# A change to a kernel

A Trainium2 kernel in raw Bass. Each change is traced through the code before it is run; then its result is given, and at the end why.

## The inputs

From the reference program:

~~~python
kernel_name = 'mk_gnn_preln_d2_gnn_r64_6a6c5a'
~~~

The reference program's inputs, by name, type and shape:

~~~text
x: float32 [100000, 48]
src: int32 [25000]
dst: int32 [25000]
edge_attr_40: float32 [25000, 40]
edge_type_8: int32 [25000]
edge_weight: float32 [25000]
edge_weight1: float32 [25000, 1]
node_type_119: int32 [100000]
node_vec: float32 [100000]
L0_gnn_W1: float32 [48, 40]
L0_gnn_b1: float32 [48]
L0_gnn_W2: float32 [48, 48]
L0_gnn_b2: float32 [48]
L0_gnn_emb: float32 [119, 32]
L0_gnn_adaptW: float32 [32, 32]
L0_gnn_gamma: float32 [48]
L0_gnn_beta: float32 [48]
L1_gnn_weight1: float32 [8, 48, 48]
L1_gnn_weight2: float32 [8, 48, 48]
L1_gnn_bias1: float32 [48]
L1_gnn_bias2: float32 [48]
~~~

## The kernel

This version passes the check below. Parts that the changes do not touch are left out, as marked.

~~~python
from contextlib import ExitStack
import concourse.bass as bass
from concourse import mybir
import numpy as np
F32 = mybir.dt.float32
I32 = mybir.dt.int32
BF16 = mybir.dt.bfloat16
ALU = mybir.AluOpType
ACT = mybir.ActivationFunctionType
AX_X = mybir.AxisListType.X
P = 128
N = 100000
E = 25000
H = 48
RAD = 40
NREL = 8
NTYPE = 119
GEMB = 32
CUTOFF = 6.0
EPS = 1e-5
TILES = 4
BE = TILES * P
NBLOCK = -(-E // BE)
COLS = NBLOCK * TILES
NR = 16
NP = NBLOCK * P * NR
NT = NP + TILES * P
NULL = N
assert NULL < NP
TW = H + 2
AW = H + 1
XW = 2 * AW
G = TILES + NR
LO = 2 * P
NHI = NP // LO
assert NHI * LO == NP
CW1 = NREL * H
KC = CW1 // P
OFF = -1.0e30
HALF = 64
PC = NR * H
HR = NR // 2
KEPT = PC + 2 * G
AHEAD = 34
ARRIVE = 8
LAG = 18
LAG1 = 4
AHEAD1 = 6
FIRST = 4
BEHIND = 2
STEPS = 14
PRERUN = FIRST + 2 * STEPS
T2S = 3
FILLS = 14
RUN = 788
assert NT * XW % (FILLS * RUN) == 0
SLOTS = 4
RES = 38
POOL_SET = 15
CONSTS = 8
LATE = 5
DRY = FILLS
def chunks_of(b):
    if b < DRY:
        return []
    left = NBLOCK - DRY
    return list(range((b - DRY) * NBLOCK // left, (b + 1 - DRY) * NBLOCK // left))
assert sum((chunks_of(b) for b in range(NBLOCK)), []) == list(range(NBLOCK))
assert max(len(chunks_of(b)) for b in range(NBLOCK)) == 2 and len(chunks_of(DRY)) == 1
def place(t):
    return sum(P * (u + 1) for u in range(t))
WIN = place(TILES)
def build(nc, table, both, xt_in_dram, xn_in_dram, types, edge_src, edge_dst, src_rows, dst_rows, edge_feat, dist, norm, rel,
          w1t, b1, w2b, embt, adaptt, gamma, beta, rw1, rb1, rw2, rb2, out):
    agg0 = nc.dram_tensor("agg0", [2 * NT, AW], F32).ap()
    agg1 = nc.dram_tensor("agg1", [NT, H], F32).ap()
    kept = nc.dram_tensor("kept", [NBLOCK, P, KEPT], F32).ap()
    x_mid = nc.dram_tensor("x_mid", [NBLOCK, P, PC], F32).ap()
    low = nc.dram_tensor("low", [NBLOCK, BE], BF16).ap()
# ... lines 80 to 85 left out
    with ExitStack() as ctx:
        def sb(name, shape, dt=F32):
            return ctx.enter_context(nc.sbuf_tensor(name, shape, dt))
        def sem(name):
            return ctx.enter_context(nc.semaphore(name))
        def ring_of(make, n, name, *args):
            return [make(f"{name}_{s}", *args) for s in range(n)]
        def pair_of(make, name, *args):
            return ring_of(make, 2, name, *args)
# ... lines 95 to 136 left out
        msg1_t = sb("msg1_t", [P, BE // 2])
        msg1 = sb("msg1", [P, TILES, H])
        ahead1 = sb("ahead1", [P, TILES])
        turned1 = sb("turned1", [P, TILES])
        once1 = ring_of(sb, LAG1, "once1", [P, TILES], I32)
        sums1 = ring_of(sb, LAG1, "sums1", [P, TILES, H])
        junk_l = t2[0][:, :, :].rearrange("p r w -> p (r w)")
        junk_q = t2[1][:, :, :].rearrange("p r w -> p (r w)")
        words = t2[2][:, :, :].rearrange("p r w -> p (r w)").bitcast(I32)
        types_in = words[:, 0:2 * NHI]
        src_in = words[0:NBLOCK, 2 * NHI:2 * NHI + BE]
        low_int = words[0:NBLOCK, 2 * NHI + BE:2 * NHI + 2 * BE]
        low_sb = kept_in[0][0:NBLOCK, 0:BE // 2].bitcast(BF16)
        with ExitStack() as stage_one:
            def sb1(name, shape, dt=F32):
                return stage_one.enter_context(nc.sbuf_tensor(name, shape, dt))
            centre = sb1("centre", [2 * H, 2 * H])
            iota_type = sb1("iota_type", [P, NTYPE])
            iota_hi = sb1("iota_hi", [P, NHI])
            iota_lo = sb1("iota_lo", [P, 2])
            bias_rows = sb1("bias_rows", [P, NR, H])
            half_pi = sb1("half_pi", [P, 1])
            w1t_sb = sb1("w1t_sb", [RAD, H])
            b1_sb = sb1("b1_sb", [P, 1])
            w2b_sb = sb1("w2b_sb", [P, H])
            embt_sb = sb1("embt_sb", [GEMB, NTYPE])
            adaptt_sb = sb1("adaptt_sb", [GEMB, GEMB])
            ada = sb1("ada", [GEMB, NTYPE])
            q_sb = sb1("q_sb", [NTYPE, NTYPE])
            dist_sb = sb1("dist_sb", [P, COLS])
            cw_a = sb1("cw_a", [P, COLS])
            cw_b = sb1("cw_b", [P, COLS])
            cw_all = sb1("cw_all", [P, COLS])
            key_all = sb1("key_all", [P, COLS], I32)
            turn0_all = sb1("turn0_all", [P, COLS])
            hi_int = sb1("hi_int", [P, COLS], I32)
            hi_all = sb1("hi_all", [P, COLS])
            zs_all = sb1("zs_all", [P, COLS])
            types_lo = sb1("types_lo", [P, 2, NHI], BF16)
            nodes = ring_of(sb1, AHEAD, "nodes", [P, TILES, TW])
            once = ring_of(sb1, LAG, "once", [P, TILES], I32)
            feat = pair_of(sb1, "feat", [RAD, BE])
            lows = pair_of(sb1, "lows", [P, BE], BF16)
            xt = pair_of(sb1, "xt", [P, NR // 2 * P])
            xn = pair_of(sb1, "xn", [P, HR * H])
            dsum = sb1("dsum", [P, HR])
            dc = pair_of(sb1, "dc", [P, HR, H])
            low_hot = sb1("low_hot", [P, 2, BE], BF16)
# ... lines 185 to 208 left out
        def x_rows(b):
            if b < NBLOCK - RES:
                return x2[b % 2][:, :, :]
            at = (NBLOCK - 1 - b) * NR
            return x_res[:, at:at + G, :]
# ... lines 214 to 223 left out
        def psum(name, shape):
            return ctx.enter_context(nc.psum_tensor(name, shape, F32))
        ps_t = psum("ps_t", [P, 512])
        ps_m = psum("ps_m", [P, 512])
        ps_qs = psum("ps_qs", [P, 2, 512])
        ps_q, ps_s = ps_qs[:, 0, :], ps_qs[:, 1, :]
        ps_flat = ps_qs[:, :, :].rearrange("p a n -> p (a n)")
        v = ps_flat[:, 0:G * H].rearrange("p (r h) -> p r h", h=H)
        ktot = ps_flat[:, G * H:G * H + G]
        yrstd = ps_flat[:, G * H + G:G * H + 2 * G]
        ps_sums1 = ps_m[:, BE // 2:BE // 2 + TILES * H]
        ps_k = pair_of(psum, "ps_k", [P, 2, 512])
        ps_c = ps_k[0]
        ps_l = [ps_k[1][:, a, 0:NHI] for a in range(2)]
        ps_h1 = ps_m[0:H, :]
        ps_gate = ps_s[:, BE // 2:BE // 2 + TILES * H]
        nodes_in = ring_of(sem, ARRIVE, "nodes_in")
        rows_in = pair_of(sem, "rows_in")
        feat_in = pair_of(sem, "feat_in")
        lows_in = pair_of(sem, "lows_in")
        xt_in = pair_of(sem, "xt_in")
        xn_in = pair_of(sem, "xn_in")
        kept_stored = pair_of(sem, "kept_stored")
        chunk_in = ring_of(sem, T2S, "chunk_in")
        ends_in = ring_of(sem, T2S, "ends_in")
        kept_got = ring_of(sem, T2S, "kept_got")
        x_stored = pair_of(sem, "x_stored")
        last_in = ring_of(sem, SLOTS, "last_in")
        out_stored = ring_of(sem, SLOTS, "out_stored")
        names = ("idx_in consts_in late_in kept_set types_in_done src_in_done rw1_in rb1_in wide_set agg1_set low_stored added0 added1 "
                 "pool_set vec_set act_set pe_set keys_set low_set "
                 "low_hot_done low_done zsel_done onehot_done turned_t_done onehot_t_done q_done logit_done "
                 "xsum_done ec_done ecsq_done var_e_done var_d_done std_done dstd_done c_done rl_done sqd_done "
                 "dsum_done dc_done rsum_done pc_done same_done turned_done once_done coef_done rstd_done coef_r_done hdst_done "
                 "h1_done gate_in_done gate_done glog_done raw_done msum_done msg_done weight_done sums_done "
                 "sums_copied "
                 "asum_done ac_done asq_done arl_done avar_done arsum_done astd_done apc_done "
                 "tot_done rtot_done ktot_done u_done y_done ysq_done yssq_done yvar_done ystd_done yrstd_done ynrm_done "
                 "ygam_done x2_done x2b_done stat_done cen_done sq_done evar_done estd_done erstd_done rel_done "
                 "h2_done h2t_done h2t_copied k0_done k1_done k2_done relu0_done relu1_done relu2_done m1_done m1_copied "
                 "m1t_done msg1_done same1_done turned1_done once1_done sums1_done sums1_copied "
                 "x_beta_done out_done").split()
        S = {n: sem(n) for n in names}
        def need(eng, semaphore, value):
            if value > 0:
                eng.wait_ge(semaphore, value)
        def uses(b, slots):
            return b // slots + 1
        blk = ctx.enter_context(nc.Block())
        @blk.sync
        def _(sp):
            def bc(a, n):
                return a.rearrange("(o n) -> o n", o=1).to_broadcast([P, n])
            def load_feat(b):
                need(sp, S["h1_done"], b - 1)
                sp.dma_start(feat[b % 2][:, :], edge_feat[b]).then_inc(feat_in[b % 2], 16)
            def load_rows(b):
                need(sp, S["same_done"], b - 1)
                sp.dma_start(rows[b % 2][:, :], src_rows[b:b + 1, :].to_broadcast([P, BE])).then_inc(rows_in[b % 2], 16)
            def load_lows(b):
                need(sp, S["low_hot_done"], b - 1)
                sp.dma_start(lows[b % 2][:, :], low[b:b + 1, :].to_broadcast([P, BE])).then_inc(lows_in[b % 2], 16)
            def load_xt(c):
                need(sp, S["c_done"], c - 1)
                need(sp, S["dc_done"], c - 1)
                sp.dma_start(xt[c % 2][0:2 * H, 0:HR // 2 * P], xt_in_dram[c]).then_inc(xt_in[c % 2], 16)
                sp.dma_start(xn[c % 2][:, :], xn_in_dram[c]).then_inc(xn_in[c % 2], 16)
            sp.dma_start(dst_all[:, :], edge_dst).then_inc(S["idx_in"], 16)
            sp.dma_start(src_in[:, :], src_rows).then_inc(S["src_in_done"], 16)
            sp.dma_start(src_all[:, :], edge_src).then_inc(S["idx_in"], 16)
            sp.dma_start(types_in[:, :], types).then_inc(S["types_in_done"], 16)
            load_rows(0)
            load_feat(0)
            sp.dma_start(adaptt_sb[:, :], adaptt).then_inc(S["consts_in"], 16)
            sp.dma_start(embt_sb[:, :], embt).then_inc(S["consts_in"], 16)
            sp.dma_start(dist_sb[:, :], dist).then_inc(S["consts_in"], 16)
            sp.dma_start(w1t_sb[:, :], w1t).then_inc(S["consts_in"], 16)
            for h in (0, HALF):
                sp.dma_start(b1_sb[h:h + H, :], b1.rearrange("(n o) -> n o", o=1)).then_inc(S["consts_in"], 16)
                sp.dma_start(w2b_sb[h:h + H + 1, :], w2b).then_inc(S["consts_in"], 16)
            sp.wait_ge(S["low_set"], 2)
            sp.dma_start(low, low_sb[:, :]).then_inc(S["low_stored"], 16)
            load_rows(1)
# ... lines 307 to 310 left out
            def load_late():
                sp.dma_start(gamma_b[:, :], bc(gamma, H)).then_inc(S["late_in"], 16)
                sp.dma_start(beta_b[:, :], bc(beta, H)).then_inc(S["late_in"], 16)
                sp.dma_start(rb2_b[:, :], bc(rb2, H)).then_inc(S["late_in"], 16)
                sp.dma_start(norm_all[:, :], norm).then_inc(S["late_in"], 16)
                sp.dma_start(rel_all[:, :], rel).then_inc(S["late_in"], 16)
            def load_weights():
                sp.wait_ge(S["pool_set"], POOL_SET + 6)
                for h in (0, HALF):
                    sp.dma_start(rw1_sb[h:h + H, :], rw1).then_inc(S["rw1_in"], 16)
                sp.dma_start(rw2_sb[:, :, 0:H], rw2.rearrange("(k p) h -> p k h", p=P)).then_inc(S["rw1_in"], 16)
                for r in range(NREL):
                    for h in (0, HALF):
                        sp.dma_start(rw1_sb[h + H + r:h + H + r + 1, r * H:(r + 1) * H],
                                     rb1.rearrange("(o n) -> o n", o=1)).then_inc(S["rb1_in"], 16)
                sp.wait_ge(S["vec_set"], 5)
                sp.dma_start(agg1[NP:NT, :].rearrange("(p r) w -> p (r w)", p=P),
                             bias_rows[:, 0:TILES, :].rearrange("p r w -> p (r w)")).then_inc(S["agg1_set"], 16)
            def store_kept(c):
                sp.wait_ge(S["kept_set"], 2)
                sp.wait_ge(S["dstd_done"], c + 1)
                sp.wait_ge(S["pc_done"], c + 1)
                sp.dma_start(kept[c], kept_out[c % 2][:, :]).then_inc(kept_stored[c % 2], 16)
# ... lines 334 to 361 left out
            def load_chunk(b):
                s = b % T2S
                need(sp, S["x2_done"], b - T2S + 1)
                sp.dma_start(t2[s][:, TILES:G, :].rearrange("p r w -> p (r w)"), wide_chunks[b]).then_inc(chunk_in[s], 16)
                sp.dma_start(kept_in[s][:, TILES * H:TILES * H + KEPT], kept[b]).then_inc(kept_got[s], 16)
            def load_rows1(b):
                need(sp, S["same1_done"], b - 1)
                sp.dma_start(rows[b % 2][:, :], dst_rows[b:b + 1, :].to_broadcast([P, BE])).then_inc(rows_in[b % 2], 16)
# ... lines 370 to 383 left out
            def load_mid(b):
                if b < NBLOCK - RES:
                    sp.dma_start(x_last[b % SLOTS][:, :], x_mid[b]).then_inc(last_in[b % SLOTS], 16)
            for b in range(SLOTS):
                load_mid(b)
            sp.wait_ge(S["added1"], 16 * COLS)
            for b in range(NBLOCK):
                s = b % SLOTS
# ... lines 392 to 398 left out
        def _(pool):
            def room(b):
                need(pool, S["hdst_done"], b - AHEAD + 1)
                need(pool, S["weight_done"], b - AHEAD + 1)
            def gather(b):
                room(b)
                for t in range(TILES):
                    gather_tile(b, t)
            def gather_tile(b, t):
                s = b % AHEAD
                c = b * TILES + t
                if t == 0:
                    need(pool, nodes_in[b % ARRIVE], 16 * TILES * (b // ARRIVE))
                pool.indirect_dma_start(nodes[s][:, t, :], None, table,
                                        bass.IndirectOffsetOnAxis(ap=dst_all[:, c:c + 1], axis=0)).then_inc(nodes_in[b % ARRIVE], 16)
            nc.gpsimd.memset(ident[:, :], 0.0).then_inc(S["pool_set"], 1)
            nc.gpsimd.memset(upto[:, :], 1.0).then_inc(S["pool_set"], 1)
            nc.gpsimd.memset(centre[:, :], -1.0 / H).then_inc(S["pool_set"], 1)
            nc.gpsimd.iota(iota_lo[:, :], pattern=[[P, 2]], base=0, channel_multiplier=1,
                           allow_small_or_imprecise_dtypes=True).then_inc(S["pool_set"], 1)
            pool.wait_ge(S["idx_in"], 32)
            gather(0)
            nc.gpsimd.iota(iota_hi[:, :], pattern=[[1, NHI]], base=0, channel_multiplier=0,
                           allow_small_or_imprecise_dtypes=True).then_inc(S["pool_set"], 1)
            nc.gpsimd.iota(iota_type[:, :], pattern=[[1, NTYPE]], base=0, channel_multiplier=0,
                           allow_small_or_imprecise_dtypes=True).then_inc(S["pool_set"], 1)
            nc.gpsimd.iota(iota_rel[:, :], pattern=[[1, NREL]], base=0, channel_multiplier=0,
                           allow_small_or_imprecise_dtypes=True).then_inc(S["pool_set"], 1)
            nc.gpsimd.iota(turn0_all[:, :], pattern=[[0, NBLOCK], [2 * P, TILES]], base=2 * NP + 1, channel_multiplier=2,
                           allow_small_or_imprecise_dtypes=True).then_inc(S["pool_set"], 1)
            nc.gpsimd.iota(turn1_all[:, :], pattern=[[0, NBLOCK], [P, TILES]], base=NP, channel_multiplier=1,
                           allow_small_or_imprecise_dtypes=True).then_inc(S["pool_set"], 1)
            nc.gpsimd.memset(gate_in[0][:, :], 1.0).then_inc(S["pool_set"], 1)
            nc.gpsimd.memset(gate_in[1][:, :], 1.0).then_inc(S["pool_set"], 1)
            nc.gpsimd.memset(half_pi[:, :], float(np.pi / 2)).then_inc(S["pool_set"], 1)
            nc.gpsimd.memset(eps[:, :], EPS).then_inc(S["pool_set"], 1)
            nc.gpsimd.memset(eps_sq[:, :], EPS * EPS).then_inc(S["pool_set"], 1)
            nc.gpsimd.memset(rw1_sb[:, :], OFF).then_inc(S["pool_set"], 1)
            pool.wait_ge(S["pool_set"], POOL_SET)
            nc.gpsimd.affine_select(out=ident[:, :], in_=ident[:, :], compare_op=ALU.not_equal, fill=1.0, base=0,
                                    pattern=[[-1, P]], channel_multiplier=1).then_inc(S["pool_set"], 1)
            nc.gpsimd.affine_select(out=upto[:, BE - P:BE], in_=upto[:, BE - P:BE], compare_op=ALU.is_ge, fill=0.0,
                                    base=0, pattern=[[-1, P]], channel_multiplier=1).then_inc(S["pool_set"], 1)
            nc.gpsimd.affine_select(out=centre[:, 0:H], in_=centre[:, 0:H], compare_op=ALU.is_ge, fill=0.0, base=H - 1,
                                    pattern=[[0, H]], channel_multiplier=-1).then_inc(S["pool_set"], 1)
            nc.gpsimd.affine_select(out=centre[:, H:2 * H], in_=centre[:, H:2 * H], compare_op=ALU.is_ge, fill=0.0, base=-H,
                                    pattern=[[0, H]], channel_multiplier=1).then_inc(S["pool_set"], 1)
            nc.gpsimd.memset(rw2_sb[:, :, :], 0.0).then_inc(S["pool_set"], 1)
            nc.gpsimd.memset(h2[:, :, :], 0.0).then_inc(S["pool_set"], 1)
            def add0(b, t):
                c = b * TILES + t
                if t == 0:
                    need(pool, S["added0"], 16 * c)
                pool.indirect_dma_start(agg0, bass.IndirectOffsetOnAxis(ap=once[b % LAG][:, t:t + 1], axis=0),
                                        sums[b % LAG][:, t, :], None, compute_op=ALU.add).then_inc(S["added0"], 16)
            for b in range(1, FIRST):
                gather(b)
# ... lines 456 to 461 left out
            for b in range(NBLOCK):
# ... lines 463 to 466 left out
                for c in range(PRERUN * TILES + BEHIND * b, PRERUN * TILES + BEHIND * (b + 1)):
                    if c < COLS:
                        if c % TILES == 0:
                            room(c // TILES)
                        gather_tile(c // TILES, c % TILES)
            pool.wait_ge(S["added0"], 16 * COLS)
            def gather_wide(b, t):
                c = b * TILES + t
                if t == 0:
                    need(pool, S["x2_done"], b - T2S + 1)
                pool.indirect_dma_start(t2[b % T2S][:, t, :], None, wide,
                                        bass.IndirectOffsetOnAxis(ap=src_all[:, c:c + 1], axis=0)).then_inc(ends_in[b % T2S], 16)
            def add1(b, t):
                c = b * TILES + t
                if t == 0:
                    pool.wait_ge(S["once1_done"], b + 1)
                    pool.wait_ge(S["sums1_copied"], b + 1)
                    need(pool, S["added1"], 16 * c)
                pool.indirect_dma_start(agg1, bass.IndirectOffsetOnAxis(ap=once1[b % LAG1][:, t:t + 1], axis=0),
                                        sums1[b % LAG1][:, t, :], None, compute_op=ALU.add).then_inc(S["added1"], 16)
            for b in range(AHEAD1):
                for t in range(TILES):
                    gather_wide(b, t)
            pool.wait_ge(S["agg1_set"], 16 * (NBLOCK + 1))
            for b in range(NBLOCK):
                for t in range(TILES):
                    add1(b, t)
                if b + AHEAD1 < NBLOCK:
                    for t in range(TILES):
                        gather_wide(b + AHEAD1, t)
            pool.wait_ge(S["added1"], 16 * COLS)
        @blk.tensor
        def _(pe):
            mm = nc.tensor.matmul
            pe.wait_ge(S["consts_in"], 16 * CONSTS)
            mm(ps_t[0:GEMB, 0:NTYPE], adaptt_sb[:, :], embt_sb[:, :], start=True, stop=True).then_inc(S["pe_set"], 1)
            pe.wait_ge(S["vec_set"], 1)
            mm(ps_q[0:NTYPE, 0:NTYPE], ada[:, :], embt_sb[:, :], start=True, stop=True).then_inc(S["pe_set"], 1)
            pe.wait_ge(S["pool_set"], POOL_SET + 6)
            pe.wait_ge(S["vec_set"], 3)
            def centred(c):
                need(pe, xt_in[c % 2], 16 * uses(c, 2))
                need(pe, S["rl_done"], c - 1)
                need(pe, S["sqd_done"], c - 1)
                for q in range(HR // 2):
                    last = mm(ps_c[:, c % 2, q * 2 * H:(q + 1) * 2 * H], xt[c % 2][0:2 * H, q * P:(q + 1) * P], centre[:, :],
                              start=True, stop=True)
                last.then_inc(S["c_done"], 1)
            def lookup(b, t):
                if t == 0:
                    pe.wait_ge(S["low_hot_done"], b + 1)
                need(pe, S["zsel_done"], b * TILES + t - 1)
                mm(ps_l[t % 2], low_hot[:, 0, t * P:(t + 1) * P], types_lo[:, 0, :], start=True, stop=False)
                mm(ps_l[t % 2], low_hot[:, 1, t * P:(t + 1) * P], types_lo[:, 1, :], start=False,
                   stop=True).then_inc(S["low_done"], 1)
            def h1(b):
                pe.wait_ge(feat_in[b % 2], 16 * uses(b, 2))
                need(pe, S["gate_in_done"], b)
                mm(ps_h1, w1t_sb[:, :], feat[b % 2][:, :], start=True, stop=True).then_inc(S["h1_done"], 1)
            def sums_within(ps, width, kept_same, m):
                for t in range(TILES):
                    for v in range(t, TILES):
                        at = place(v) + t * P
                        last = mm(ps[:, t * width:(t + 1) * width], kept_same[:, at:at + P], m[:, v, :],
                                  start=(v == t), stop=(v == TILES - 1))
                return last
            def sums0(b):
                pe.wait_ge(S["msg_done"], b + 1)
                pe.wait_ge(S["weight_done"], b + 1)
                pe.wait_ge(S["same_done"], b + 1)
                need(pe, S["sums_copied"], b)
                pe.wait_ge(S["glog_done"], b + 1)
                sums_within(ps_s, AW, same[b % 2], msg[b % 2]).then_inc(S["sums_done"], 1)
# ... lines 540 to 542 left out
            for b in range(NBLOCK):
# ... lines 544 to 548 left out
                for t in range(TILES):
                    last = nc.tensor.transpose(ps_t[0:NTYPE, t * P:(t + 1) * P], onehot[:, t, :], ident[:, :])
                last.then_inc(S["turned_t_done"], 1)
                for c in chunks_of(b)[:1]:
                    if c + 1 < NBLOCK:
# ... lines 554 to 558 left out
                for t in range(TILES):
                    last = mm(ps_q[:, t * NTYPE:(t + 1) * NTYPE], onehot_t[:, t * P:(t + 1) * P], q_sb[:, :], start=True, stop=True)
                last.then_inc(S["q_done"], 1)
                if b + 1 < NBLOCK:
                    lookup(b + 1, 2)
# ... lines 564 to 566 left out
                for t in range(TILES):
                    last = mm(ps_gate[:, t * H:(t + 1) * H], gate_in[b % 2][0:H + 1, t * P:(t + 1) * P], w2b_sb[0:H + 1, :],
                              start=True, stop=True)
                last.then_inc(S["gate_done"], 1)
                if b + 1 < NBLOCK:
                    h1(b + 1)
# ... lines 573 to 625 left out
        def _(act):
            A = nc.scalar.activation
# ... lines 628 to 631 left out
            def hidden(c):
                s = c % 2
                act.wait_ge(S["c_done"], c + 1)
                need(act, S["pc_done"], c - 1)
                need(act, S["var_d_done"], c - 1)
                A(sqd[s][:, 0:HR, :].rearrange("p r f -> p (r f)"), ps_c[:, s, 0:HR * H], ACT.Square)
                A(rl[s][:, 0:HR, :].rearrange("p r f -> p (r f)"), ps_c[:, s, 0:HR * H], ACT.Relu)
                act.wait_ge(S["dc_done"], c + 1)
                A(sqd[s][:, HR:NR, :], dc[s][:, :, :], ACT.Square).then_inc(S["sqd_done"], 1)
                A(rl[s][:, HR:NR, :], dc[s][:, :, :], ACT.Relu).then_inc(S["rl_done"], 1)
            def dense_std(c):
                k = kept_out[c % 2]
                act.wait_ge(S["var_d_done"], c + 1)
                need(act, kept_stored[c % 2], 16 * (c // 2))
                A(k[:, PC + TILES:PC + G], k[:, PC + G + TILES:KEPT], ACT.Sqrt, bias=eps[:, :], scale=1.0 / H).then_inc(S["dstd_done"], 1)
            def gate_hidden(b):
                act.wait_ge(S["h1_done"], b + 1)
                need(act, S["gate_done"], b - 1)
                A(gate_in[b % 2][0:H, :], ps_h1, ACT.Silu, bias=b1_sb[0:H, :], scale=1.0).then_inc(S["gate_in_done"], 1)
            def sums0_copy(b):
                act.wait_ge(S["sums_done"], b + 1)
                need(act, S["added0"], 16 * TILES * (b - LAG + 1))
                nc.scalar.copy(sums[b % LAG][:, :, :].rearrange("p t w -> p (t w)"), ps_s[:, 0:TILES * AW]).then_inc(S["sums_copied"], 1)
# ... lines 655 to 683 left out
            for b in range(-1, NBLOCK + 3):
# ... lines 685 to 712 left out
                if 0 <= f < NBLOCK:
                    act.wait_ge(S["k1_done"], f + 1)
                    A(hid1[:, 1, :, :], ps_k[1][:, :, 0:BE // 2], ACT.Relu).then_inc(S["relu1_done"], 1)
                    act.wait_ge(S["k2_done"], f + 1)
                    A(hid1[:, 2, :, :], ps_k[0][:, :, 0:BE // 2], ACT.Relu).then_inc(S["relu2_done"], 1)
                if 0 <= b < NBLOCK:
                    act.wait_ge(S["y_done"], b + 1)
# ... lines 720 to 749 left out
        def _(dve):
            V = nc.vector
            def cols(a, n):
                return a.unsqueeze(2).to_broadcast([P, a.shape[1], n])
            def each(a, n):
                return a.unsqueeze(1).to_broadcast([P, n, a.shape[1]])
            dve.wait_ge(S["src_in_done"], 16)
            V.tensor_scalar(low_int[:, :], src_in[:, :], LO - 1, None, ALU.bitwise_and).then_inc(S["low_set"], 1)
            dve.wait_ge(S["low_set"], 1)
            V.tensor_copy(low_sb[:, :], low_int[:, :]).then_inc(S["low_set"], 1)
            dve.wait_ge(S["types_in_done"], 16)
            V.tensor_copy(types_lo[:, :, :].rearrange("p k n -> p (k n)"), types_in[:, :])
            dve.wait_ge(S["idx_in"], 32)
            V.tensor_scalar(hi_int[:, :], src_all[:, :], 8, None, ALU.logical_shift_right).then_inc(S["keys_set"], 1)
            V.tensor_scalar(key_all[:, :], src_all[:, :], 2.0, 1.0, ALU.mult, ALU.add).then_inc(S["keys_set"], 1)
            dve.wait_ge(S["keys_set"], 2)
            V.tensor_copy(hi_all[:, :], hi_int[:, :]).then_inc(S["keys_set"], 1)
            dve.wait_ge(S["pool_set"], POOL_SET)
            V.tensor_tensor(turn0_all[:, :], turn0_all[:, :], key_all[:, :], ALU.subtract).then_inc(S["keys_set"], 1)
            V.tensor_tensor(turn1_all[:, :], turn1_all[:, :], dst_all[:, :], ALU.subtract).then_inc(S["keys_set"], 1)
            dve.wait_ge(S["consts_in"], 16 * CONSTS)
            dve.wait_ge(S["pe_set"], 1)
            V.tensor_copy(ada[:, :], ps_t[0:GEMB, 0:NTYPE]).then_inc(S["vec_set"], 1)
            dve.wait_ge(S["pe_set"], 2)
            V.tensor_copy(q_sb[:, :], ps_q[0:NTYPE, 0:NTYPE]).then_inc(S["vec_set"], 1)
            dve.wait_ge(S["pool_set"], POOL_SET + 4)
            V.tensor_tensor(centre[:, :], centre[:, :], ident[0:2 * H, 0:2 * H], ALU.add).then_inc(S["vec_set"], 1)
            V.tensor_scalar(cw_all[:, :], dist_sb[:, :], -1.0, CUTOFF, ALU.mult, ALU.min).then_inc(S["act_set"], 1)
            V.tensor_scalar(cw_b[:, :], dist_sb[:, :], CUTOFF, None, ALU.min).then_inc(S["act_set"], 1)
            dve.wait_ge(S["act_set"], 2)
            V.tensor_tensor(cw_a[:, :], cw_all[:, :], cw_b[:, :], ALU.max).then_inc(S["vec_set"], 1)
            for s in range(2):
                V.memset(kept_out[s][:, PC:KEPT], 0.0).then_inc(S["kept_set"], 1)
            def low_masks(b):
                dve.wait_ge(lows_in[b % 2], 16 * uses(b, 2))
                need(dve, S["low_done"], b * TILES)
                for k in range(2):
                    last = V.tensor_scalar(low_hot[:, k, :], lows[b % 2][:, :], iota_lo[:, k:k + 1], None, ALU.is_equal)
                last.then_inc(S["low_hot_done"], 1)
            def type_of(b, t):
                c = b * TILES + t
                dve.wait_ge(S["low_done"], c + 1)
                V.scalar_tensor_tensor(out=junk_l[:, t * NHI:(t + 1) * NHI], in0=iota_hi[:, :], scalar=hi_all[:, c:c + 1], in1=ps_l[t % 2],
                                       op0=ALU.is_equal, op1=ALU.mult, accum_out=zs_all[:, c:c + 1]).then_inc(S["zsel_done"], 1)
            dve.wait_ge(S["keys_set"], 5)
            low_masks(0)
            for t in range(TILES):
                type_of(0, t)
            dve.wait_ge(S["act_set"], 3)
            V.tensor_scalar(cw_a[:, :], cw_b[:, :], 1.0, 0.5, ALU.add, ALU.mult).then_inc(S["act_set"], 1)
            dve.wait_ge(S["act_set"], 4)
            V.scalar_tensor_tensor(out=cw_all[:, :], in0=dist_sb[:, :], scalar=CUTOFF, in1=cw_a[:, :],
                                   op0=ALU.is_lt, op1=ALU.mult).then_inc(S["act_set"], 1)
            dve.wait_ge(S["act_set"], 5)
            dve.wait_ge(S["pool_set"], POOL_SET + 6)
            def same_up_to(b, keys, counts, t0=0, t1=TILES):
                for t in range(t0, t1):
                    n = P * (t + 1)
                    at = place(t)
                    last = V.scalar_tensor_tensor(out=same[b % 2][:, at:at + n], in0=rows[b % 2][:, 0:n],
                                                  scalar=keys[:, b * TILES + t:b * TILES + t + 1], in1=upto[:, BE - n:BE],
                                                  op0=ALU.is_equal, op1=ALU.mult, accum_out=counts[:, t:t + 1])
                return last
            def dense_sum(c):
                dve.wait_ge(xn_in[c % 2], 16 * uses(c, 2))
                V.tensor_reduce(dsum[:, :], xn[c % 2][:, :].rearrange("p (r f) -> p r f", f=H), AX_X, ALU.add).then_inc(S["dsum_done"], 1)
            def dense_centre(c):
                dve.wait_ge(S["dsum_done"], c + 1)
                need(dve, S["rl_done"], c - 1)
                need(dve, S["sqd_done"], c - 1)
                V.scalar_tensor_tensor(out=dc[c % 2][:, :, :], in0=cols(dsum[:, :], H), scalar=-1.0 / H,
                                       in1=xn[c % 2][:, :].rearrange("p (r f) -> p r f", f=H), op0=ALU.mult, op1=ALU.add).then_inc(S["dc_done"], 1)
            def dense_var(c):
                dve.wait_ge(S["kept_set"], 2)
                dve.wait_ge(S["sqd_done"], c + 1)
                need(dve, kept_stored[c % 2], 16 * (c // 2))
                V.tensor_reduce(kept_out[c % 2][:, PC + G + TILES:KEPT], sqd[c % 2][:, :, :], AX_X, ALU.add).then_inc(S["var_d_done"], 1)
            def dense_mean(c):
                dve.wait_ge(S["rl_done"], c + 1)
                V.tensor_reduce(rsum[:, :], rl[c % 2][:, :, :], AX_X, ALU.add).then_inc(S["rsum_done"], 1)
            def dense_out(c):
                dve.wait_ge(S["rsum_done"], c + 1)
                V.scalar_tensor_tensor(out=kept_out[c % 2][:, 0:PC].rearrange("p (r f) -> p r f", r=NR), in0=cols(rsum[:, :], H),
                                       scalar=-1.0 / H, in1=rl[c % 2][:, :, :], op0=ALU.mult, op1=ALU.add).then_inc(S["pc_done"], 1)
            for b in range(NBLOCK):
                s = b % 2
# ... lines 836 to 842 left out
                V.tensor_tensor(onehot[:, :, :], each(iota_type[:, :], TILES),
                                node[:, :, H + 1:H + 2].bitcast(I32).to_broadcast([P, TILES, NTYPE]),
                                ALU.is_equal).then_inc(S["onehot_done"], 1)
                V.tensor_reduce(xsum[:, :], node[:, :, 0:H], AX_X, ALU.add).then_inc(S["xsum_done"], 1)
                dve.wait_ge(rows_in[s], 16 * uses(b, 2))
# ... lines 848 to 863 left out
                V.scalar_tensor_tensor(out=turned[:, :], in0=ahead[:, :], scalar=1.0, in1=turn0_all[:, at:at + TILES], op0=ALU.is_gt,
                                       op1=ALU.mult).then_inc(S["turned_done"], 1)
                V.tensor_tensor(coef[:, :], node[:, :, H:H + 1].rearrange("p t o -> p (t o)"), cw_all[:, at:at + TILES],
                                ALU.mult).then_inc(S["coef_done"], 1)
                for c in mid:
                    dense_mean(c)
# ... lines 870 to 874 left out
                        dense_centre(c + 1)
                if b + 1 < NBLOCK:
                    type_of(b + 1, 0)
                    type_of(b + 1, 1)
                for c in mid:
                    dense_out(c)
                dve.wait_ge(S["std_done"], b + 1)
                V.reciprocal(rstd[:, :], estd0[:, :]).then_inc(S["rstd_done"], 1)
                dve.wait_ge(S["q_done"], b + 1)
                dve.wait_ge(S["zsel_done"], (b + 1) * TILES)
                for t in range(TILES):
                    last = V.scalar_tensor_tensor(out=junk_q[:, t * NTYPE:(t + 1) * NTYPE], in0=iota_type[:, :],
                                                  scalar=zs_all[:, at + t:at + t + 1],
                                                  in1=ps_q[:, t * NTYPE:(t + 1) * NTYPE], op0=ALU.is_equal, op1=ALU.mult,
                                                  accum_out=logit[:, t:t + 1])
                last.then_inc(S["logit_done"], 1)
                dve.wait_ge(S["rstd_done"], b + 1)
                dve.wait_ge(S["coef_done"], b + 1)
                V.tensor_tensor(coef_r[:, :], coef[:, :], rstd[:, :], ALU.mult).then_inc(S["coef_r_done"], 1)
                if b + 1 < NBLOCK:
                    type_of(b + 1, 2)
# ... lines 896 to 899 left out
                if b == 2:
                    dve.wait_ge(S["late_in"], 16 * LATE)
                    V.tensor_copy(bias_rows[:, :, :], each(rb2_b[:, :], NR)).then_inc(S["vec_set"], 1)
                for c in late:
                    if c + 1 < NBLOCK:
                        dense_sum(c + 1)
                    dense_var(c)
                dve.wait_ge(S["logit_done"], b + 1)
                dve.wait_ge(S["gate_done"], b + 1)
                V.tensor_tensor(glog[:, :, :], ps_gate.rearrange("p (t h) -> p t h", h=H), cols(logit[:, :], H), ALU.add).then_inc(S["glog_done"], 1)
                for c in late:
                    if c + 1 < NBLOCK:
                        dense_centre(c + 1)
                    dense_mean(c)
                dve.wait_ge(S["coef_r_done"], b + 1)
                V.scalar_tensor_tensor(out=hdst[:, :, :], in0=ec[:, :, :], scalar=0.0, in1=cols(coef_r[:, :], H), op0=ALU.max,
                                       op1=ALU.mult).then_inc(S["hdst_done"], 1)
                dve.wait_ge(S["hdst_done"], b + 1)
                dve.wait_ge(S["glog_done"], b + 1)
                V.tensor_tensor(raw[:, :, :], glog[:, :, :], hdst[:, :, :], ALU.mult).then_inc(S["raw_done"], 1)
                for c in late:
                    dense_out(c)
                dve.wait_ge(S["raw_done"], b + 1)
                V.tensor_reduce(msum[:, :], raw[:, :, :], AX_X, ALU.add).then_inc(S["msum_done"], 1)
                dve.wait_ge(S["msum_done"], b + 1)
                need(dve, S["sums_done"], b - 1)
                V.scalar_tensor_tensor(out=msg[s][:, :, 0:H], in0=cols(msum[:, :], H), scalar=-1.0 / H, in1=raw[:, :, :], op0=ALU.mult,
                                       op1=ALU.add).then_inc(S["msg_done"], 1)
            S2 = TILES * H
            ST, ES = S2 + PC, S2 + PC + G
            for b in range(-1, NBLOCK + 2):
                a, e, d = b + 1, b - 1, b - 2
                yes = 0 <= b < NBLOCK
                on = t2[b % T2S]
# ... lines 934 to 936 left out
                if yes:
                    dve.wait_ge(chunk_in[b % T2S], 16 * uses(b, T2S))
                    V.tensor_scalar(tot[:, :], on[:, :, XW - 1:XW].rearrange("p r o -> p (r o)"), 1e-8, None, ALU.max).then_inc(S["tot_done"], 1)
                if a < NBLOCK:
                    dve.wait_ge(ends_in[a % T2S], 16 * TILES * uses(a, T2S))
# ... lines 942 to 948 left out
                if yes:
                    dve.wait_ge(S["rtot_done"], b + 1)
                    dve.wait_ge(kept_got[b % T2S], 16 * uses(b, T2S))
                    dve.wait_ge(S["astd_done"], b + 1)
                    V.tensor_tensor(ktot, rtot[:, :], kin[:, ST:ST + G], ALU.mult).then_inc(S["ktot_done"], 1)
                if a < NBLOCK:
                    dve.wait_ge(S["asum_done"], a + 1)
                    need(dve, S["arl_done"], a)
                    V.scalar_tensor_tensor(out=ac[:, :, :], in0=cols(asum[:, :], H), scalar=-1.0 / H, in1=on_a[:, 0:TILES, 0:H],
                                           op0=ALU.mult, op1=ALU.add).then_inc(S["ac_done"], 1)
                if yes:
                    dve.wait_ge(S["ktot_done"], b + 1)
                    need(dve, S["x2_done"], b)
                    V.tensor_tensor(v, on[:, :, AW:AW + H], cols(ktot, H), ALU.mult).then_inc(S["u_done"], 1)
                if 0 <= e < NBLOCK:
                    dve.wait_ge(S["stat_done"], e + 1)
# ... lines 965 to 967 left out
                    V.tensor_tensor(h2[:, :, H:H + NREL], each(iota_rel[:, :], TILES),
                                    rel_all[:, e * TILES:(e + 1) * TILES].unsqueeze(2).to_broadcast([P, TILES, NREL]),
                                    ALU.is_equal).then_inc(S["rel_done"], 1)
                if yes:
                    dve.wait_ge(S["u_done"], b + 1)
# ... lines 973 to 1017 left out
                if yes:
                    dve.wait_ge(S["ystd_done"], b + 1)
                    V.reciprocal(yrstd, ystd[:, :]).then_inc(S["yrstd_done"], 1)
                    dve.wait_ge(S["yrstd_done"], b + 1)
                    V.tensor_tensor(v, y[:, :, :], cols(yrstd, H), ALU.mult).then_inc(S["ynrm_done"], 1)
                    dve.wait_ge(S["ynrm_done"], b + 1)
                    V.tensor_tensor(v, v, each(gamma_b[:, :], G), ALU.mult).then_inc(S["ygam_done"], 1)
                    dve.wait_ge(S["ygam_done"], b + 1)
                    if b < NBLOCK - RES:
# ... lines 1027 to 1042 left out
def kernel(**inputs):
# ... lines 1044 to 1047 left out
    def edges(v, fill=0):
        full = np.full((ep,), fill, v.dtype)
        full[:E] = v.reshape(-1)
        return full.reshape(NBLOCK, TILES, P)
    def columns(v):
        return v.transpose(2, 0, 1).reshape(P, COLS)
# ... lines 1054 to 1056 left out
    kinds = np.zeros((NP,), np.int32)
# ... lines 1058 to 1062 left out
    both = np.zeros((NT, XW), np.float32)
    both[:NP, :H] = x
    feat = np.zeros((ep, RAD), np.float32)
    feat[:E] = a["edge_attr_40"]
    arrays = {
        "table": table,
        "both": both,
        "xt": x.reshape(NBLOCK, P, NR // 2, 2, H)[:, :, 0:HR // 2].transpose(0, 3, 4, 2, 1).reshape(NBLOCK, 2 * H, HR // 2 * P),
        "xn": x.reshape(NBLOCK, P, NR * H)[:, :, HR * H:],
        "types": kinds.reshape(NHI, 2, P).transpose(2, 1, 0).reshape(P, 2 * NHI),
        "edge_src": columns(src),
        "edge_dst": columns(dst),
        "src_rows": src.reshape(NBLOCK, BE),
        "dst_rows": dst.reshape(NBLOCK, BE),
        "edge_feat": feat.reshape(NBLOCK, BE, RAD).transpose(0, 2, 1),
        "dist": columns(edges(a["edge_weight"])),
        "norm": columns(edges(a["edge_weight1"])),
        "rel": columns(edges(a["edge_type_8"])),
        "w1t": a["L0_gnn_W1"].T,
# ... lines 1082 to 1094 left out
    for name, v in arrays.items():
        v = np.ascontiguousarray(v)
        given[f"in_{name}"] = v
        aps.append(nc.dram_tensor(f"in_{name}", v.shape, mybir.dt.from_np(v.dtype), kind="ExternalInput").ap())
    out = nc.dram_tensor("out_0", (NP, H), F32, kind="ExternalOutput").ap()
# ... lines 1100 to 1103 left out
~~~

## The check

Each version is built for the chip and then run in the instruction-level simulator with its race detector on. The run must end, and the outputs must be finite and agree with the reference within bounds. A version can fail by a data race, a semaphore race, a deadlock, NaN or inf, wrong values, a read of memory that it has not written, or a refusal by the build. The simulator fills memory that was never written with NaN and refuses most reads of bytes that still belong to an earlier tile.

## Change 1, to the kernel above

~~~diff
--- before.py
+++ after.py
@@ -34,6 +34,10 @@
 LO = 2 * P
 NHI = NP // LO
 assert NHI * LO == NP
+PACK = 3
+HW = -(-NHI // PACK)
+BITS = 7
+assert NTYPE <= 1 << BITS and BITS * PACK < 24
 CW1 = NREL * H
 KC = CW1 // P
 OFF = -1.0e30
@@ -143,16 +147,17 @@
         junk_l = t2[0][:, :, :].rearrange("p r w -> p (r w)")
         junk_q = t2[1][:, :, :].rearrange("p r w -> p (r w)")
         words = t2[2][:, :, :].rearrange("p r w -> p (r w)").bitcast(I32)
-        types_in = words[:, 0:2 * NHI]
-        src_in = words[0:NBLOCK, 2 * NHI:2 * NHI + BE]
-        low_int = words[0:NBLOCK, 2 * NHI + BE:2 * NHI + 2 * BE]
+        types_at = 2 * PACK * HW
+        types_in = words[:, 0:types_at].rearrange("p (k c n) -> p k c n", k=2, c=PACK)
+        src_in = words[0:NBLOCK, types_at:types_at + BE]
+        low_int = words[0:NBLOCK, types_at + BE:types_at + 2 * BE]
         low_sb = kept_in[0][0:NBLOCK, 0:BE // 2].bitcast(BF16)
         with ExitStack() as stage_one:
             def sb1(name, shape, dt=F32):
                 return stage_one.enter_context(nc.sbuf_tensor(name, shape, dt))
             centre = sb1("centre", [2 * H, 2 * H])
             iota_type = sb1("iota_type", [P, NTYPE])
-            iota_hi = sb1("iota_hi", [P, NHI])
+            iota_hi = sb1("iota_hi", [P, HW])
             iota_lo = sb1("iota_lo", [P, 2])
             bias_rows = sb1("bias_rows", [P, NR, H])
             half_pi = sb1("half_pi", [P, 1])
@@ -171,8 +176,13 @@
             turn0_all = sb1("turn0_all", [P, COLS])
             hi_int = sb1("hi_int", [P, COLS], I32)
             hi_all = sb1("hi_all", [P, COLS])
-            zs_all = sb1("zs_all", [P, COLS])
-            types_lo = sb1("types_lo", [P, 2, NHI], BF16)
+            class_all = sb1("class_all", [P, COLS])
+            shift_all = sb1("shift_all", [P, COLS], I32)
+            packed = sb1("packed", [P, TILES])
+            packed_int = sb1("packed_int", [P, TILES], I32)
+            opened = sb1("opened", [P, TILES], I32)
+            zs_all = sb1("zs_all", [P, COLS], I32)
+            types_lo = sb1("types_lo", [P, 2, PACK, HW], BF16)
             nodes = ring_of(sb1, AHEAD, "nodes", [P, TILES, TW])
             once = ring_of(sb1, LAG, "once", [P, TILES], I32)
             feat = pair_of(sb1, "feat", [RAD, BE])
@@ -234,7 +244,7 @@
         ps_sums1 = ps_m[:, BE // 2:BE // 2 + TILES * H]
         ps_k = pair_of(psum, "ps_k", [P, 2, 512])
         ps_c = ps_k[0]
-        ps_l = [ps_k[1][:, a, 0:NHI] for a in range(2)]
+        ps_l = [ps_k[1][:, t % 2, t // 2 * HW:(t // 2 + 1) * HW] for t in range(TILES)]
         ps_h1 = ps_m[0:H, :]
         ps_gate = ps_s[:, BE // 2:BE // 2 + TILES * H]
         nodes_in = ring_of(sem, ARRIVE, "nodes_in")
@@ -251,7 +261,7 @@
         last_in = ring_of(sem, SLOTS, "last_in")
         out_stored = ring_of(sem, SLOTS, "out_stored")
         names = ("idx_in consts_in late_in kept_set types_in_done src_in_done rw1_in rb1_in wide_set agg1_set low_stored added0 added1 "
-                 "pool_set vec_set act_set pe_set keys_set low_set "
+                 "class_set unpacked_done opened_done zs_done pool_set vec_set act_set pe_set keys_set low_set "
                  "low_hot_done low_done zsel_done onehot_done turned_t_done onehot_t_done q_done logit_done "
                  "xsum_done ec_done ecsq_done var_e_done var_d_done std_done dstd_done c_done rl_done sqd_done "
                  "dsum_done dc_done rsum_done pc_done same_done turned_done once_done coef_done rstd_done coef_r_done hdst_done "
@@ -291,7 +301,7 @@
             sp.dma_start(dst_all[:, :], edge_dst).then_inc(S["idx_in"], 16)
             sp.dma_start(src_in[:, :], src_rows).then_inc(S["src_in_done"], 16)
             sp.dma_start(src_all[:, :], edge_src).then_inc(S["idx_in"], 16)
-            sp.dma_start(types_in[:, :], types).then_inc(S["types_in_done"], 16)
+            sp.dma_start(words[:, 0:types_at], types).then_inc(S["types_in_done"], 16)
             load_rows(0)
             load_feat(0)
             sp.dma_start(adaptt_sb[:, :], adaptt).then_inc(S["consts_in"], 16)
@@ -418,7 +428,7 @@
                            allow_small_or_imprecise_dtypes=True).then_inc(S["pool_set"], 1)
             pool.wait_ge(S["idx_in"], 32)
             gather(0)
-            nc.gpsimd.iota(iota_hi[:, :], pattern=[[1, NHI]], base=0, channel_multiplier=0,
+            nc.gpsimd.iota(iota_hi[:, :], pattern=[[1, HW]], base=0, channel_multiplier=0,
                            allow_small_or_imprecise_dtypes=True).then_inc(S["pool_set"], 1)
             nc.gpsimd.iota(iota_type[:, :], pattern=[[1, NTYPE]], base=0, channel_multiplier=0,
                            allow_small_or_imprecise_dtypes=True).then_inc(S["pool_set"], 1)
@@ -515,10 +525,12 @@
             def lookup(b, t):
                 if t == 0:
                     pe.wait_ge(S["low_hot_done"], b + 1)
-                need(pe, S["zsel_done"], b * TILES + t - 1)
-                mm(ps_l[t % 2], low_hot[:, 0, t * P:(t + 1) * P], types_lo[:, 0, :], start=True, stop=False)
-                mm(ps_l[t % 2], low_hot[:, 1, t * P:(t + 1) * P], types_lo[:, 1, :], start=False,
-                   stop=True).then_inc(S["low_done"], 1)
+                need(pe, S["zsel_done"], (b - 1) * TILES + t + 1)
+                for k in range(2):
+                    for c in range(PACK):
+                        last = mm(ps_l[t], low_hot[:, k, t * P:(t + 1) * P], types_lo[:, k, c, :],
+                                  start=(k == 0 and c == 0), stop=(k == 1 and c == PACK - 1))
+                last.then_inc(S["low_done"], 1)
             def h1(b):
                 pe.wait_ge(feat_in[b % 2], 16 * uses(b, 2))
                 need(pe, S["gate_in_done"], b)
@@ -758,12 +770,22 @@
             dve.wait_ge(S["low_set"], 1)
             V.tensor_copy(low_sb[:, :], low_int[:, :]).then_inc(S["low_set"], 1)
             dve.wait_ge(S["types_in_done"], 16)
-            V.tensor_copy(types_lo[:, :, :].rearrange("p k n -> p (k n)"), types_in[:, :])
+            for c in range(PACK):
+                V.tensor_scalar(types_lo[:, :, c, :], types_in[:, :, c, :], float(1 << (BITS * c)), None, ALU.mult)
             dve.wait_ge(S["idx_in"], 32)
             V.tensor_scalar(hi_int[:, :], src_all[:, :], 8, None, ALU.logical_shift_right).then_inc(S["keys_set"], 1)
             V.tensor_scalar(key_all[:, :], src_all[:, :], 2.0, 1.0, ALU.mult, ALU.add).then_inc(S["keys_set"], 1)
             dve.wait_ge(S["keys_set"], 2)
             V.tensor_copy(hi_all[:, :], hi_int[:, :]).then_inc(S["keys_set"], 1)
+            dve.wait_ge(S["keys_set"], 3)
+            V.tensor_scalar(class_all[:, :], hi_all[:, :], float(HW), None, ALU.is_ge).then_inc(S["class_set"], 1)
+            dve.wait_ge(S["class_set"], 1)
+            V.scalar_tensor_tensor(out=class_all[:, :], in0=hi_all[:, :], scalar=float(2 * HW), in1=class_all[:, :], op0=ALU.is_ge,
+                                   op1=ALU.add).then_inc(S["class_set"], 1)
+            dve.wait_ge(S["class_set"], 2)
+            V.scalar_tensor_tensor(out=hi_all[:, :], in0=class_all[:, :], scalar=-float(HW), in1=hi_all[:, :], op0=ALU.mult,
+                                   op1=ALU.add).then_inc(S["class_set"], 1)
+            V.tensor_scalar(shift_all[:, :], class_all[:, :], float(BITS), None, ALU.mult).then_inc(S["class_set"], 1)
             dve.wait_ge(S["pool_set"], POOL_SET)
             V.tensor_tensor(turn0_all[:, :], turn0_all[:, :], key_all[:, :], ALU.subtract).then_inc(S["keys_set"], 1)
             V.tensor_tensor(turn1_all[:, :], turn1_all[:, :], dst_all[:, :], ALU.subtract).then_inc(S["keys_set"], 1)
@@ -789,12 +811,30 @@
             def type_of(b, t):
                 c = b * TILES + t
                 dve.wait_ge(S["low_done"], c + 1)
-                V.scalar_tensor_tensor(out=junk_l[:, t * NHI:(t + 1) * NHI], in0=iota_hi[:, :], scalar=hi_all[:, c:c + 1], in1=ps_l[t % 2],
-                                       op0=ALU.is_equal, op1=ALU.mult, accum_out=zs_all[:, c:c + 1]).then_inc(S["zsel_done"], 1)
+                need(dve, S["unpacked_done"], b)
+                V.scalar_tensor_tensor(out=junk_l[:, t * HW:(t + 1) * HW], in0=iota_hi[:, :], scalar=hi_all[:, c:c + 1], in1=ps_l[t],
+                                       op0=ALU.is_equal, op1=ALU.mult, accum_out=packed[:, t:t + 1]).then_inc(S["zsel_done"], 1)
+            def unpack(b):
+                dve.wait_ge(S["zsel_done"], (b + 1) * TILES)
+                need(dve, S["opened_done"], b)
+                V.tensor_copy(packed_int[:, :], packed[:, :]).then_inc(S["unpacked_done"], 1)
+            def open_type(b):
+                dve.wait_ge(S["unpacked_done"], b + 1)
+                need(dve, S["zs_done"], b)
+                V.tensor_tensor(opened[:, :], packed_int[:, :], shift_all[:, b * TILES:(b + 1) * TILES],
+                                ALU.logical_shift_right).then_inc(S["opened_done"], 1)
+            def keep_type(b):
+                dve.wait_ge(S["opened_done"], b + 1)
+                V.tensor_scalar(zs_all[:, b * TILES:(b + 1) * TILES], opened[:, :], (1 << BITS) - 1, None,
+                                ALU.bitwise_and).then_inc(S["zs_done"], 1)
             dve.wait_ge(S["keys_set"], 5)
+            dve.wait_ge(S["class_set"], 4)
             low_masks(0)
             for t in range(TILES):
                 type_of(0, t)
+            unpack(0)
+            open_type(0)
+            keep_type(0)
             dve.wait_ge(S["act_set"], 3)
             V.tensor_scalar(cw_a[:, :], cw_b[:, :], 1.0, 0.5, ALU.add, ALU.mult).then_inc(S["act_set"], 1)
             dve.wait_ge(S["act_set"], 4)
@@ -881,7 +921,7 @@
                 dve.wait_ge(S["std_done"], b + 1)
                 V.reciprocal(rstd[:, :], estd0[:, :]).then_inc(S["rstd_done"], 1)
                 dve.wait_ge(S["q_done"], b + 1)
-                dve.wait_ge(S["zsel_done"], (b + 1) * TILES)
+                dve.wait_ge(S["zs_done"], b + 1)
                 for t in range(TILES):
                     last = V.scalar_tensor_tensor(out=junk_q[:, t * NTYPE:(t + 1) * NTYPE], in0=iota_type[:, :],
                                                   scalar=zs_all[:, at + t:at + t + 1],
@@ -911,16 +951,22 @@
                     if c + 1 < NBLOCK:
                         dense_centre(c + 1)
                     dense_mean(c)
+                if b + 1 < NBLOCK:
+                    unpack(b + 1)
                 dve.wait_ge(S["coef_r_done"], b + 1)
                 V.scalar_tensor_tensor(out=hdst[:, :, :], in0=ec[:, :, :], scalar=0.0, in1=cols(coef_r[:, :], H), op0=ALU.max,
                                        op1=ALU.mult).then_inc(S["hdst_done"], 1)
                 dve.wait_ge(S["hdst_done"], b + 1)
                 dve.wait_ge(S["glog_done"], b + 1)
                 V.tensor_tensor(raw[:, :, :], glog[:, :, :], hdst[:, :, :], ALU.mult).then_inc(S["raw_done"], 1)
+                if b + 1 < NBLOCK:
+                    open_type(b + 1)
                 for c in late:
                     dense_out(c)
                 dve.wait_ge(S["raw_done"], b + 1)
                 V.tensor_reduce(msum[:, :], raw[:, :, :], AX_X, ALU.add).then_inc(S["msum_done"], 1)
+                if b + 1 < NBLOCK:
+                    keep_type(b + 1)
                 dve.wait_ge(S["msum_done"], b + 1)
                 need(dve, S["sums_done"], b - 1)
                 V.scalar_tensor_tensor(out=msg[s][:, :, 0:H], in0=cols(msum[:, :], H), scalar=-1.0 / H, in1=raw[:, :, :], op0=ALU.mult,
@@ -1069,7 +1115,7 @@
         "both": both,
         "xt": x.reshape(NBLOCK, P, NR // 2, 2, H)[:, :, 0:HR // 2].transpose(0, 3, 4, 2, 1).reshape(NBLOCK, 2 * H, HR // 2 * P),
         "xn": x.reshape(NBLOCK, P, NR * H)[:, :, HR * H:],
-        "types": kinds.reshape(NHI, 2, P).transpose(2, 1, 0).reshape(P, 2 * NHI),
+        "types": np.pad(kinds, (0, PACK * HW * LO - NP)).reshape(PACK, HW, 2, P).transpose(3, 2, 0, 1).reshape(P, 2 * PACK * HW),
         "edge_src": columns(src),
         "edge_dst": columns(dst),
         "src_rows": src.reshape(NBLOCK, BE),
~~~

### Trace

1. Hunks in order.
- Constants: `PACK = 3`, `HW = -(-NHI // PACK)`, `BITS = 7`.
- Scratch views in `t2[2]`: `types_in` becomes 4-D, and `src_in` and `low_int` move up. `iota_hi` shrinks to HW columns.
- New SBUF: `class_all`, `shift_all`, `packed`, `packed_int`, `opened`. `zs_all` becomes I32 and `types_lo` becomes [P, 2, 3, HW].
- PSUM: `ps_l` goes from two tiles, one per bank, to four tiles in the two banks of `ps_k[1]`.
- New semaphores: `class_set`, `unpacked_done`, `opened_done`, `zs_done`.
- The types DMA target and the iota pattern follow the new widths.
- `lookup`: new wait value, six matmuls instead of two.
- Vector set-up: three scaled writes of `types_lo`, then the class, reduced hi and shift computations.
- `type_of` writes `packed`; `unpack`, `open_type` and `keep_type` follow. The logit wait moves to `zs_done`. Host array `types` is padded and repacked.

2. Sizes. NBLOCK = 49, COLS = 196, NP = 49·128·16 = 100352, NHI = 392, HW = 131, so PACK·HW = 393. `types_at` = 786. The scratch ends at 786 + 1024 = 1810 words. The view `on[:, :, XW-1:XW]` with G = 20 and XW = 102 implies 2040 words, so it fits. SBUF growth: three I32/F32 arrays' worth of changes net to about 0.6 KiB (+784 +784 +48 +4 −1044), and the full total is not printed.

3. Is the packing exact? A type is at most 118, seven bits. Multiplied by 1, 128 or 16384 it keeps seven significant bits, so bf16 holds it exactly. The sum of three stays below 2^21, so the fp32 accumulation in PSUM and the copy to int32 are exact. The host layout is `reshape(PACK, HW, 2, P).transpose(3, 2, 0, 1)`: node = (c·131 + n)·256 + k·128 + p. With hi = src >> 8, class = (hi ≥ 131) + (hi ≥ 262) and reduced hi = hi − 131·class. Node 99999 has hi = 390, class 2, n = 128, shift 14. The values come out right.

4. The class chain. `class_all` is written, then `wait_ge(class_set, 1)`, then rewritten in place. After a wait for 2, `hi_all` is rewritten, and `shift_all` reads only `class_all`. `hi_all` itself is guarded by `wait_ge(keys_set, 3)`, and before the first `type_of` stands `wait_ge(class_set, 4)`. The reads are ordered.

5. The unpack chain. For block 0: four `type_of` bring `zsel_done` to 4, `unpack(0)` waits 4 and sets `unpacked_done` 1, `open_type(0)` waits 1, `keep_type(0)` waits `opened_done` 1 and sets `zs_done` 1. In loop trip 0, `type_of(1, t)` needs `unpacked_done` 1, already met, so `packed` is not overwritten early. `unpack(1)` waits `zsel_done` 8; the call `type_of(b+1, 3)` must lie in left-out lines 896 to 899. The last trip, b = 48, skips all three by `b + 1 < NBLOCK`. The logit wait for 49 is met by `keep_type(48)` in trip 47. No cycle shows.

6. Operand legality. `bitwise_and` with an immediate on I32 is already used for `low_int`. The tensor shift takes two I32 tensors and an I32 output, and in raw-bit mode shifts are exact. `zs_all` as an int32 `[P, 1]` scalar is converted to fp32 on load, as the Trainium skill's Vector page says. Nothing here is refused.

7. The accumulation groups in PSUM. Tile 2 starts with `start=True` in the bank that holds tile 0's finished result. That clears bits, not data, over the bank. Each group's six matmuls are contiguous in PE order, so no open group loses its bits. The values in columns 0:131 survive.

8. Bank use across engines. `ps_l[t]` is `ps_k[1][:, t % 2, t // 2 * HW : ...]`, with each `a` index a 512-column fp32 bank. Tile 0 is bank 0 columns 0:131, tile 2 is bank 0 columns 131:262, tiles 1 and 3 likewise in bank 1. The columns are disjoint but the banks and partitions are shared. What orders `type_of(b, 0)`, a Vector read of bank 0, against `lookup(b, 2)`, a PE write of bank 0?
   - Before: `need(pe, S["zsel_done"], b * TILES + t - 1)`. For b = 0, t = 2 it waited for 1, which is `type_of(0, 0)`.
   - After: `need(pe, S["zsel_done"], (b - 1) * TILES + t + 1)`. For b = 0, t = 2 it is −1, so `need` emits no wait. For b = 1, t = 2 it is 3, which is `type_of(0, 2)`, not the fifth increment from `type_of(1, 0)`.

9. Does something else order the pair? In the prologue, `type_of(0, 0)` waits `low_done` ≥ 1 and then reads bank 0; the PE goes on. The calls `lookup(0, t)` lie in left-out lines 540 to 542, but `lookup` itself is printed: its only waits are `low_hot_done` at t = 0 and the now empty `zsel_done`. So after tile 0, nothing printed holds `lookup(0, 2)` until the read of tile 0 has ended. The other direction is also open: `low_done` ≥ 1 says nothing of tile 2.
   In the loop, `lookup(b + 1, 2)` follows the q matmuls, while `type_of(b + 1, 0)` stands on Vector before the wait for `q_done`. The q matmuls depend on the one-hot transposes, made from work earlier on Vector in the same trip. `zsel_done` is the only semaphore that `type_of` increments, and the PE's value 4b + 3 is already reached by the previous block. Lines 554 to 558 are left out, so an incidental order there cannot be excluded; none is visible.

10. Is sharing a bank at disjoint columns a fault? The Trainium skill's PSUM page says a TensorE write and a Vector read in one bank × quadrant at once raise a collision, same bytes or not, and that the guard must go by bank. The kernel itself keeps this rule: `sums0` waits `glog_done` b + 1 before writing `ps_s` columns 0:204, although the Vector read of `ps_gate` lies in columns 256:448 of that bank. That wait has no other purpose visible in the columns. So removing the analogous guard is a real conflict, repeated for tiles 1 and 3 in bank 1.

11. Timing. Six matmuls of 131 columns take about 340 ns warm or 650 ns cold per tile, against roughly 270 ns for the read. In the prologue the accesses may miss each other in time, but no wait guarantees it. In the loop, Vector has dense work around its reads and may fall behind the PE, so an overlap there is quite possible.

12. Weighing. The arithmetic, layout, new semaphores and operand forms close. The open place is `lookup(b, t)`: its relaxed wait protects the columns of its own tile and no longer the bank, so PE writes to tile 2 or 3 are unordered with Vector reads of tile 0 or 1. The forecast is a data race of the PSUM bank kind, met first at block 0 or in the first loop trips. The residual doubt is whether the detector needs an actual overlap in time.

Verdict before the run: it fails with a data race (chance of passing: 17 in 100).

### Result

The version failed with a data race.

~~~text
PsumBankConflict: PSUM bank conflict (core 0): DVE READ(ps_k_1) and the earlier PE WRITE(ps_k_1) both use PSUM bank 6, partitions 0-31, and nothing orders them: the earlier instruction is PE instruction #21 and engine DVE is only synchronized with PE instructions through #9.
Prior Instruction I-4096 :  PE Matmult out=[dt.float32@ps_k_1_set+131:[[1024, 128], [1, 131]]] in=[dt.bfloat16@types_lo_set+655:[[786, 128], [1, 131]], dt.bfloat16@low_hot_set+768:[[1024, 128], [1, 128]]] start_tensor_calc=False stop_tensor_calc=True tile_size=(128, 128) tile_position=(0, 0)  update:S[low_done]++1
Current Instruction I-13372 : DVE TensorScalarPtr wait:S[low_done]>=1 out=[dt.float32@t2_0_set:[[1960, 128], [1, 131]], dt.float32@packed_set:[[4, 128], [1, 1]]] in=[dt.float32@iota_hi_set:[[131, 128], [1, 131]], dt.float32@hi_all_set:[[196, 128], [1, 1]], dt.float32@ps_k_1_set:[[1024, 128], [1, 131]]] op0=AluOpType.is_equal reverse0=False op1=AluOpType.mult reverse1=False apply_transpose=False is_tensor_scalar_addr=False is_scalar_tensor_tensor=True is_tensor_tensor_scan=False negate_second_output=False  update:S[zsel_done]++1
~~~

## Trying a fix

Steps 8 and 9 found it. PE #21, writing `ps_k_1` at +131, ends `lookup(0, 2)`; the DVE read at offset 0 is `type_of(0, 0)`, synchronized only through #9, the end of `lookup(0, 0)`. The wait must again guard the bank.

~~~diff
--- before.py
+++ after.py
@@ -526,5 +526,5 @@
                 if t == 0:
                     pe.wait_ge(S["low_hot_done"], b + 1)
-                need(pe, S["zsel_done"], (b - 1) * TILES + t + 1)
+                need(pe, S["zsel_done"], b * TILES + t - 1)
                 for k in range(2):
                     for c in range(PACK):
~~~

Tile t now waits until the preceding read in its bank is done: tile 2 for tile 0's, the next tile 0 for the previous tile 2's. The new vector waits count earlier vector work, so no cycle appears, provided that the left-out calls stand as before. Packing and its six matmuls stay. The remaining risk is a hidden second fault, chiefly the int32 scalar `zs_all` or the integer shift. Chance of passing: 88 in 100.

The patched version passed the check.

The run confirms that the restored wait orders the pair and that the check finds no second fault behind it: the int32 scalar and the integer shift, named as risks, passed. The version was not run on a chip. The patch cures the fault and keeps the packing and the four column ranges. It takes back the PE's freedom to write a tile before the read of its bank neighbour has ended. The PE is again at most two tiles ahead of the reads, so with this wait two column ranges, one per bank, would do.

## Why change 1 failed

The deciding rule is on the Trainium skill's PSUM page, and the check enforces it: accesses of two engines to one bank × quadrant must be ordered, whatever the columns. Before the change, `b * TILES + t - 1` supplied that order, because tiles of equal `t % 2` took turns in one bank.

Results on a chip may be harmed: by the same page, overlapping accesses raise `PSUM_COLLISION` and the reader mostly gets wrong data. This was not run.

The trace in hindsight. The forecast of the failure was right. Step 8 decided it.

Step 2 is false in "XW = 102 implies 2040 words": AW = 49, so XW = 98 and 20·98 = 1960, as `t2_0_set:[[1960, 128]` shows. 1810 still fits.

Step 10 is false in "`ps_s` columns 0:204": TILES·AW = 4·49 = 196.

Steps 5 and 9 leaned partly on left-out lines, for `type_of(b+1, 3)` and the `lookup(0, t)` calls.

On step 12's doubt about needing overlap in time, the message gives as its ground that "nothing orders them", in block 0, and names no overlap. The in-loop pairs of step 9 were not reported on their own; the patched version's wait covers them too.

To carry over. When PSUM tiles get separate columns of a shared bank and a cross-engine wait is loosened to match, recompute the wait per bank × quadrant, not per column range, starting with the first trip, where `need` may emit no wait.
